# A change to a kernel

A Trainium2 kernel in raw Bass. Each change is traced through the code before it is run; then its result is given, and at the end why.

## The inputs

From the reference program:

~~~python
kernel_name = 'mk_decoder_preln_d1_seqx_r4_36b8fe'
~~~

The reference program's inputs, by name, type and shape:

~~~text
x: float32 [32, 256, 256]
ctx_768: float32 [32, 77, 192]
L0_attn_Wq: float32 [64, 256]
L0_attn_Wk: float32 [64, 256]
L0_attn_Wphi: float32 [64]
L0_attn_Wy_w: float32 [256, 256]
L0_attn_Wy_b: float32 [256]
L0_attn_We_w: float32 [256, 64]
L0_attn_We_b: float32 [256]
L0_xattn_Wq: float32 [256, 256]
L0_xattn_bq: float32 [256]
L0_xattn_Wk: float32 [192, 256]
L0_xattn_bk: float32 [256]
L0_xattn_Wv: float32 [192, 256]
L0_xattn_bv: float32 [256]
L0_xattn_Wo: float32 [256, 256]
L0_xattn_bo: float32 [256]
L0_ffn_Wr: float32 [256, 8]
L0_ffn_br: float32 [8]
L0_ffn_W1: float32 [8, 256, 512]
L0_ffn_b1: float32 [8, 512]
L0_ffn_W2: float32 [8, 512, 256]
L0_ffn_b2: float32 [8, 256]
~~~

## The kernel

This version passes the check below. Parts that the changes do not touch are left out, as marked.

~~~python
import concourse.bass as bass
from concourse import mybir
from contextlib import ExitStack
F32 = mybir.dt.float32
BF16 = mybir.dt.bfloat16
ALU = mybir.AluOpType
ACT = mybir.ActivationFunctionType
AX = mybir.AxisListType
I32 = mybir.dt.int32
B, N, C, A = 32, 256, 256, 64
CD, NK, H, D = 192, 77, 16, 16
E, F = 8, 512
P = 128
UNITS = B * N // P
PAIRS = P // 2
CHUNK = 8
STEPS = PAIRS // CHUNK
GROUPS = 4
SIDE = PAIRS // GROUPS
# ... lines 20 to 25 stand in the diff
AT_ID, AT_WEIGHT, AT_MEAN, AT_SCALE = range(C, C + 4)
ROUTE = 16 + B * N // P + TILES + 1
NO_ROW = 2.0 * B * N
EPS_RHO, EPS_DEN, EPS_LN = 1e-8, 1e-9, 1e-5
ON_POOL, ON_ACT = (2, 6), (1, 4, 7)
ON_DVE = tuple(p for p in range(CHUNK) if p not in ON_POOL + ON_ACT)
def wait(eng, sem, n):
    if isinstance(n, int) and n <= 0:
        return
    eng.wait_ge(sem, n)
def is_unit(n):
    return not isinstance(n, int) or 0 <= n < UNITS
def is_tile(t):
    return not isinstance(t, int) or 0 <= t < TILES
def is_batch(n):
    return not isinstance(n, int) or 0 <= n < B
def decoder(nc, x, ctxT, wq, wk, wphi, wy, wy_b, we, we_b, xwq, xbq, xwk, xbk, xwv, xbv, xwo, xbo,
# ... lines 43 to 46 left out
    with ExitStack() as ctx:
        def sb(name, shape, dt=F32):
            return ctx.enter_context(nc.sbuf_tensor(name, shape, dt))
# ... lines 50 to 57 stand in the diff
        eps_ln = sb("eps_ln", [P, 1])
        phi = sb("phi", [P, 1])
        selw = sb("selw", [P, SIDE, 32])
        selb = sb("selb", [3 * 32, SIDE, P], BF16)
        wq_s = sb("wq_s", [P, KC, P])
        wk_s = sb("wk_s", [P, KC, P])
        wy_s = sb("wy_s", [P, KC, C])
        we_s = sb("we_s", [P, C + 1])
        vbias = sb("vbias", [P, C])
        minus_rho = sb("minus_rho", [A, P])
        xin = sb("xin", [P, 2, C])
        xnT = sb("xnT", [P, KC, N])
# ... lines 70 to 73 left out
        k2 = sb("k2", [P, 2, N])
        q2 = sb("q2", [P, 2, 2, GROUPS, SIDE])
        vy = sb("vy", [P, 2, 2, C + 1])
        nmax = sb("nmax", [P, 1])
        ex = sb("ex", [P, N])
        rem = sb("rem", [P, N])
        parts = sb("parts", [P, 3, N], BF16)
        g3 = sb("g3", [3 * 32, 2, GROUPS, N], BF16)
        exT = sb("exT", [P, 2, P])
        ew = sb("ew", [P, 2, GROUPS, SIDE])
        ew2 = sb("ew2", [P, GROUPS, 2, SIDE])
        xres = sb("xres", [P, 2, C])
        den = sb("den", [P, 1])
        rden = sb("rden", [P, 1])
        x1 = sb("x1", [P, C])
        xwq_s = sb("xwq_s", [P, KC, C])
        xwk_s = sb("xwk_s", [CC, 2, C])
        xwv_s = sb("xwv_s", [CC, 2, C])
        xwo_s = sb("xwo_s", [P, KC, C])
        xbq_s = sb("xbq_s", [P, KC])
        xbk_s = sb("xbk_s", [P, KC])
# ... lines 95 to 97 left out
        cT = sb("cT", [CC, 2, NK])
        kT = sb("kT", [P, KC, NK])
        kbd = sb("kbd", [P, KC, H // 2, NK])
        vx = sb("vx", [NK, H, D + 1])
# ... lines 102 to 105 left out
        xn2 = sb("xn2", [P, C])
        xn2T = sb("xn2T", [P, KC, P])
        qT = sb("qT", [P, KC, P])
        hmax = sb("hmax", [P, H])
        pr = sb("pr", [P, H, NK])
        pT = sb("pT", [NK, H, P])
        hden = sb("hden", [P, H])
        att = sb("att", [P, H, D])
        attT = sb("attT", [P, KC, P])
        x1b = sb("x1b", [P, C])
        pay = sb("pay", [P, 2, ROW])
        st3 = sb("st3", [P, 6])
        sd3 = sb("sd3", [P, 1])
        xn3 = sb("xn3", [P, C])
        xn3T = sb("xn3T", [P, KC, P])
        wr_s = sb("wr_s", [P, KC, E])
        br_s = sb("br_s", [P, E])
        tri = sb("tri", [P, 2, P])
# ... lines 124 to 127 left out
        lg = sb("lg", [P, E])
# ... lines 129 to 131 left out
        oh = sb("oh", [P, E])
        base = sb("base", [P, E])
        rank = sb("rank", [P, E])
# ... lines 135 to 139 left out
        s_setup = sem("setup_vector")
        s_vb_ps = sem("vbias_psum")
        s_x_in = sem("x_loaded")
        s_ctx_in = sem("context_loaded")
# ... lines 144 to 154 left out
        s_k = sem("k_ready")
        s_vy_ps = sem("vy_in_psum")
        s_vy = sem("vy_ready")
        s_relu_dve = sem("relu_vector")
        s_relu_act = sem("relu_scalar")
        s_relu_pool = sem("relu_pool")
        s_sqrt = sem("sqrt_done")
        s_scores = sem("scores_ready")
        s_nmax = sem("negmax_ready")
        s_ex = sem("exp_ready")
# ... lines 165 to 170 left out
        s_summed = sem("pairs_summed")
        s_exT_ps = sem("exT_in_psum")
        s_exT = sem("exT_ready")
        s_ew2 = sem("ew2_ready")
        s_o_ps = sem("o_in_psum")
        s_den = sem("den_ready")
        s_rden = sem("rden_ready")
        s_x1 = sem("x1_ready")
# ... lines 179 to 182 left out
        s_xn2 = sem("ln2_rows")
        s_xn2T_ps = sem("xn2T_in_psum")
        s_xn2T = sem("xn2T_ready")
        s_qT_ps = sem("qT_in_psum")
        s_qT = sem("qT_ready")
        s_kv_ps = sem("kv_in_psum")
        s_kT = sem("kT_ready")
        s_vx = sem("vx_ready")
        s_kbd = sem("kbd_ready")
        s_xs_ps = sem("xscores_in_psum")
        s_hmax = sem("head_max_ready")
        s_sub = sem("xscores_shifted")
        s_pr = sem("probs_ready")
        s_pT_ps = sem("pT_in_psum")
        s_pT = sem("pT_ready")
        s_pv_ps = sem("pv_in_psum")
        s_hden = sem("head_den_ready")
        s_att = sem("att_ready")
        s_attT_ps = sem("attT_in_psum")
        s_attT = sem("attT_ready")
        s_x1b = sem("x1_with_bias")
        s_y_ps = sem("xattn_out_in_psum")
        s_x2 = sem("x2_ready")
# ... lines 206 to 210 left out
        s_xn3T_ps = sem("xn3T_in_psum")
        s_xn3T = sem("xn3T_ready")
        s_lg_ps = sem("logits_in_psum")
        s_lg = sem("logits_ready")
# ... lines 215 to 218 left out
        s_oh = sem("onehot_ready")
        s_rank_ps = sem("rank_in_psum")
        s_rank = sem("rank_ready")
        s_base = sem("base_moved")
# ... lines 223 to 229 left out
        stage = e[:].rearrange("p u j q n -> p (u j q n)")
# ... lines 231 to 508 left out
            return e[:, v_par, j, p, :]
# ... lines 510 to 519 stand in the diff
                wait(eng, s_q, 2 * (b + 1))
            wait(eng, s_summed, 32 * (v - 2) + 4 * j + 4)
        @block.gpsimd
        def _(pool):
            pool.wait_ge(s_const, 16 * len(consts))
# ... lines 525 to 531 stand in the diff
                        for p in ON_POOL:
                            op = nc.gpsimd.tensor_scalar(
                                pair_ap(cc % 2, j, p), k2[:, cc // 2, :], query(cc // 2, cc % 2, j, p), 0.0,
                                ALU.add, ALU.max)
                        op.then_inc(s_relu_pool, 1)
# ... lines 537 to 565 left out
        def _(act):
            act.wait_ge(s_const, 16 * len(consts))
            act.wait_ge(s_setup, SETUP)
# ... lines 569 to 582 stand in the diff
                            op = nc.scalar.activation(pair_ap(cc % 2, j, p), k2[:, cc // 2, :], ACT.Relu,
                                                      bias=query(cc // 2, cc % 2, j, p))
                        op.then_inc(s_relu_act, 1)
# ... lines 586 to 589 left out
                    if step == 6 and is_unit(v - 3):
                        act.wait_ge(s_mv3, v - 2)
                        wait(act, s_rs3, v - 3)
                        nc.scalar.activation(sd3[:], pay[:, 1 - c % 2, AT_SCALE:AT_SCALE + 1], ACT.Sqrt,
                                             bias=eps_ln[:]).then_inc(s_sd3, 1)
            def background(v, b, c, step):
                odd, last, pb = c % 2, (c + 1) % 2, c // 2
                nb = (pb + odd) % 2
                if step == 0:
                    if odd and is_batch(b + 1):
                        act.wait_ge(s_mv1, 2 * (b + 2))
                        wait(act, s_rs1, b + 1)
                        nc.scalar.activation(sd1[:], mv1[:, :, 1], ACT.Sqrt, bias=eps_ln[:]).then_inc(s_sd1, 1)
                    if is_unit(v - 1):
# ... lines 604 to 610 stand in the diff
                        nc.scalar.activation(els[:], lg[:], ACT.Exp, accum_out=sume[:]).then_inc(s_els, 1)
                    if is_unit(v - 3):
                        act.wait_ge(s_sub, 4 * (v - 2))
                        nc.scalar.activation(pr[:], pr[:], ACT.Exp, scale=D ** -0.5).then_inc(s_pr, 1)
# ... lines 615 to 629 stand in the diff
                        nc.scalar.activation(pT[:, 4 * g:4 * g + 4, :],
                                             bk[0:NK, :].rearrange("p (h q) -> p h q", h=4), ACT.Copy
# ... lines 632 to 660 stand in the diff
        @block.tensor
# ... lines 662 to 859 stand in the diff
            moe_matmuls(pe)
        @block.vector
        def _(dve):
            nc.vector.memset(eps_rho[:], EPS_RHO).then_inc(s_setup, 1)
            nc.vector.memset(eps_ln[:], EPS_LN).then_inc(s_setup, 1)
# ... lines 865 to 867 left out
            nc.vector.memset(we_s[:, C:C + 1], 0.0).then_inc(s_setup, 1)
            nc.vector.memset(ew2[:], 0.0).then_inc(s_setup, 1)
            dve.wait_ge(s_const, 16 * len(consts))
            nc.vector.tensor_scalar(selw[:].rearrange("p s m -> p (s m)"), stage[:, 0:512], phi[:], None, ALU.mult
                                    ).then_inc(s_setup, 1)
# ... lines 873 to 879 stand in the diff
            def ln1_stats(b):
# ... lines 881 to 889 left out
            def weigh(n, par, j, p):
                s, g = 2 * j + p // 4, p % 4
                if p % 2 == 0:
# ... lines 893 to 899 stand in the diff
            def slot(v, b, c):
# ... lines 901 to 907 stand in the diff
                        wait(dve, s_ew2, 2 * (n - 1))
                    for p in range(CHUNK):
                        if is_unit(n):
                            weigh(n, par, j, p)
                        if is_unit(vv) and p in ON_DVE:
# ... lines 913 to 925 left out
            def softmax(v, b, c, step, p):
                odd, last, pb = c % 2, (c + 1) % 2, c // 2
                nb = (pb + 1) % 2
                n = v - 1
                if is_unit(n):
# ... lines 931 to 937 stand in the diff
                        wait(dve, s_g3, 192 * n)
                        nc.vector.tensor_copy(parts[:, 0, :], ex[:]).then_inc(s_hi, 1)
                    if step == 0 and p == 7:
                        dve.wait_ge(s_hi, v)
                        nc.vector.tensor_tensor(rem[:], ex[:], parts[:, 0, :], ALU.subtract).then_inc(s_r1, 1)
# ... lines 943 to 949 left out
                if odd and is_batch(b + 1):
# ... lines 951 to 958 left out
                    if step == 2 and p == 7:
                        dve.wait_ge(s_q_ps, b + 2)
                        wait(dve, s_relu_act, 8 * (v - 1))
                        wait(dve, s_relu_pool, 8 * (v - 1))
                        wait(dve, s_relu_dve, 8 * (v - 1))
                        for i in range(2):
# ... lines 965 to 971 stand in the diff
                    wait(dve, s_o_ps, v - 2)
                    for i in range(2):
                        half = slice(A * i, A * i + A)
                        nc.vector.tensor_copy(ew2[half, :, i, :], ew[half, odd, :, :]).then_inc(s_ew2, 1)
            def residual(v, b, c, step, p):
                odd, pb = c % 2, c // 2
                nb = (pb + 1) % 2
                n = v - 2
                if is_unit(n):
# ... lines 981 to 987 stand in the diff
                        nc.vector.reciprocal(rden[:], den[:]).then_inc(s_rden, 1)
                    if step == 4 and p == 2:
                        dve.wait_ge(s_rden, n + 1)
# ... lines 991 to 997 stand in the diff
                        wait(dve, s_mv2, n)
                        nc.vector.bn_stats(st2[:], x1[:]).then_inc(s_st2, 1)
# ... lines 1000 to 1006 left out
                    if step == 5 and p == 1:
                        dve.wait_ge(s_rs2, n + 1)
# ... lines 1009 to 1022 stand in the diff
                n, z, w = v - 3, v - 4, v - 5
                if is_unit(n):
                    row = pay[:, 1 - odd, :]
                    if step == 6 and p == 3:
                        dve.wait_ge(s_x2, n + 1)
# ... lines 1028 to 1036 left out
                    if step == 7 and p == 4:
                        dve.wait_ge(s_rs3, n + 1)
                        wait(dve, s_xn3T_ps, n)
                        nc.vector.tensor_scalar(xn3[:], row[:, 0:C], row[:, AT_MEAN:AT_MEAN + 1],
                                                row[:, AT_SCALE:AT_SCALE + 1], ALU.subtract, ALU.mult
                                                ).then_inc(s_xn3, 1)
                if is_unit(z):
# ... lines 1044 to 1050 stand in the diff
                        nc.vector.tensor_reduce(nlmax[:], lg[:], AX.X, ALU.max, negate=True).then_inc(s_lmax, 1)
                    if step == 4 and p == 6:
                        dve.wait_ge(s_lmax, z + 1)
                        nc.vector.tensor_scalar(lg[:], lg[:], nlmax[:], None, ALU.add).then_inc(s_lsub, 1)
# ... lines 1055 to 1062 left out
                    if step == 5 and p == 4:
                        dve.wait_ge(s_kmax, z + 1)
                        wait(dve, s_pos, z)
                        wait(dve, s_rank_ps, z)
                        nc.vector.tensor_scalar(oh[:], key[:], kmax[:], None, ALU.is_equal).then_inc(s_oh, 1)
# ... lines 1068 to 1077 stand in the diff
                                                       op0=ALU.mult, op1=ALU.add, accum_out=pos[:]
# ... lines 1079 to 1087 left out
            def cross(v, b, c, step, p):
                odd, pb = c % 2, c // 2
                nb = (pb + 1) % 2
                n, late = v - 2, v - 3
# ... lines 1092 to 1120 stand in the diff
                    nc.vector.tensor_reduce(hmax[:, 4 * g:4 * g + 4], bk, AX.X, ALU.max).then_inc(s_hmax, 1)
                    dve.wait_ge(s_hmax, 4 * n + g + 1)
                    nc.vector.tensor_tensor(pr[:, 4 * g:4 * g + 4, :], bk,
                                            hmax[:, 4 * g:4 * g + 4].unsqueeze(2).to_broadcast([P, 4, NK]),
                                            ALU.subtract).then_inc(s_sub, 1)
# ... lines 1126 to 1141 left out
    half = np.arange(P) // A
    selw = (m[None, None, :] == 16 * half[:, None, None] + s[None, :, None]).astype(np.float32)
    k = np.arange(96) % 32
    selb = (k[:, None, None] == 16 * half[None, None, :] + s[None, :, None]).astype(np.float32)
# ... lines 1146 to 1177 left out
~~~

## The check

Each version is built for the chip and then run in the instruction-level simulator with its race detector on. The run must end, and the outputs must be finite and agree with the reference within bounds. A version can fail by a data race, a semaphore race, a deadlock, NaN or inf, wrong values, a read of memory that it has not written, or a refusal by the build. The simulator fills memory that was never written with NaN and refuses most reads of bytes that still belong to an earlier tile.

## Change 1, to the kernel above

~~~diff
--- before.py
+++ after.py
@@ -20,6 +20,7 @@
 KC = C // P
 CC = CD // 2
 LAG = 2
+RELU_AHEAD, SQRT_AHEAD = 2, 1
 REGION = B * N + P
 TILES = B * N // P + E
 ROW = C + 4
@@ -50,8 +51,12 @@
         def sem(name):
             return ctx.enter_context(nc.semaphore(name))
         bank = [ctx.enter_context(nc.psum_tensor(f"bank{i}", [P, 512], F32)) for i in range(8)]
-        score_bank, weight_bank = bank[0:2], bank[2:4]
-        xa, xb, sa, sb_ = bank[4], bank[5], bank[6], bank[7]
+        score_bank = [bank[0][:, N * i:N * i + N] for i in range(2)]
+        weight_bank = bank[1:5]
+        work0, work1, work2 = bank[5], bank[6], bank[7]
+        out_ps, rank_ps, logit_ps = work1[:, E:E + C + 1], work0[:, 0:2 * E], work1[:, 0:E]
+        exT_ps, xn2T_ps, y_ps = work2[:, N:2 * N], work0[:, C:2 * C], work1[:, C:2 * C]
+        k_ctx_ps, v_ctx_ps = work2[:, C:C + KC * NK], work2[0:NK, 0:C]
         e = sb("e", [P, 2, STEPS, CHUNK, N])
         ident = sb("ident", [P, P])
         eps_rho = sb("eps_rho", [P, 1])
@@ -510,10 +515,10 @@
         def query(b_par, u, j, p):
             s = 2 * j + p // GROUPS
             return q2[:, b_par, u, p % GROUPS, s:s + 1]
-        def ahead(v, b, c, step):
-            if step + 1 < STEPS:
-                return v, b, c, step + 1
-            return v + 1, (b + c % 2), (c + 1) % 4, 0
+        def ahead(v, b, c, step, by):
+            if step + by < STEPS:
+                return v, b, c, step + by
+            return v + 1, (b + c % 2), (c + 1) % 4, step + by - STEPS
         def wait_relu(eng, v, b, j):
             if j == 0:
                 wait(eng, s_k, b + 1)
@@ -525,7 +530,7 @@
             pool.wait_ge(s_setup, SETUP)
             def slot(v, b, c):
                 for step in range(STEPS):
-                    vv, bb, cc, j = ahead(v, b, c, step)
+                    vv, bb, cc, j = ahead(v, b, c, step, RELU_AHEAD)
                     if is_unit(vv):
                         wait_relu(pool, vv, bb, j)
                         take_waits(pool)
@@ -569,14 +574,15 @@
             def slot(v, b, c):
                 odd, last, pb = c % 2, (c + 1) % 2, c // 2
                 for step in range(STEPS):
-                    if is_unit(v):
-                        wait(act, s_relu_dve, 8 * v + step + 1)
-                        wait(act, s_relu_pool, 8 * v + step + 1)
-                        wait(act, s_relu_act, 8 * v + step + 1)
-                        ej = e[:, odd, step, :, :]
+                    vs, _, cs, js = ahead(v, b, c, step, SQRT_AHEAD)
+                    if is_unit(vs):
+                        wait(act, s_relu_dve, 8 * vs + js + 1)
+                        wait(act, s_relu_pool, 8 * vs + js + 1)
+                        wait(act, s_relu_act, 8 * vs + js + 1)
+                        ej = e[:, cs % 2, js, :, :]
                         nc.scalar.activation(ej, ej, ACT.Sqrt, bias=eps_rho[:]).then_inc(s_sqrt, 1)
                     background(v, b, c, step)
-                    vv, bb, cc, j = ahead(v, b, c, step)
+                    vv, bb, cc, j = ahead(v, b, c, step, RELU_AHEAD)
                     if is_unit(vv):
                         wait_relu(act, vv, bb, j)
                         for p in ON_ACT:
@@ -604,7 +610,7 @@
                         act.wait_ge(s_nmax, v)
                         wait(act, s_exT_ps, v - 1)
                         wait(act, s_split, v - 1)
-                        nc.scalar.activation(ex[:], score_bank[last][:, 0:N], ACT.Exp, bias=nmax[:]).then_inc(s_ex, 1)
+                        nc.scalar.activation(ex[:], score_bank[last], ACT.Exp, bias=nmax[:]).then_inc(s_ex, 1)
                     if is_unit(v - 5):
                         act.wait_ge(s_lsub, v - 4)
                         wait(act, s_wt, v - 5)
@@ -615,15 +621,15 @@
                 if step == 1 and odd and is_batch(b + 1):
                     act.wait_ge(s_xnT_ps, b + 2)
                     wait(act, s_vy_ps, b + 1)
-                    nc.scalar.activation(xnT[:], sa[:, :].rearrange("p (k n) -> p k n", k=KC), ACT.Copy
+                    nc.scalar.activation(xnT[:], work2[:, :].rearrange("p (k n) -> p k n", k=KC), ACT.Copy
                                          ).then_inc(s_xnT, 1)
                 if step == 1 and is_unit(v - 4):
                     act.wait_ge(s_xn3T_ps, v - 3)
                     wait(act, s_lg_ps, v - 4)
-                    nc.scalar.activation(xn3T[:], sb_[:, 0:C].rearrange("p (k n) -> p k n", k=KC), ACT.Copy
+                    nc.scalar.activation(xn3T[:], work2[:, 0:C].rearrange("p (k n) -> p k n", k=KC), ACT.Copy
                                          ).then_inc(s_xn3T, 1)
                 if step in (1, 2) and is_unit(v - 3):
-                    for i, bk in ((0, xa), (1, xb)):
+                    for i, bk in ((0, work0), (1, work1)):
                         g = 2 * (step - 1) + i
                         act.wait_ge(s_pT_ps, 4 * (v - 3) + g + 1)
                         wait(act, s_pv_ps, v - 3)
@@ -632,29 +638,29 @@
                                              ).then_inc(s_pT, 1)
                 if step == 3 and odd and is_batch(b + 1):
                     act.wait_ge(s_k_ps, b + 2)
-                    nc.scalar.activation(k2[:, nb, :], sa[:, 0:N], ACT.Copy).then_inc(s_k, 1)
+                    nc.scalar.activation(k2[:, nb, :], work2[:, 0:N], ACT.Copy).then_inc(s_k, 1)
                 if step == 4:
                     if is_unit(v - 3):
                         act.wait_ge(s_attT_ps, v - 2)
                         wait(act, s_y_ps, v - 3)
-                        nc.scalar.activation(attT[:], xb[:, 0:C].rearrange("p (k n) -> p k n", k=KC), ACT.Copy
+                        nc.scalar.activation(attT[:], work0[:, 0:C].rearrange("p (k n) -> p k n", k=KC), ACT.Copy
                                              ).then_inc(s_attT, 1)
                 if step == 5:
                     if is_unit(v - 1):
                         act.wait_ge(s_exT_ps, v)
                         wait(act, s_o_ps, v - 1)
-                        nc.scalar.activation(exT[:], sa[:, 0:N].rearrange("p (k n) -> p k n", k=2), ACT.Copy
+                        nc.scalar.activation(exT[:], exT_ps.rearrange("p (k n) -> p k n", k=2), ACT.Copy
                                              ).then_inc(s_exT, 1)
                     if is_unit(v - 2):
                         act.wait_ge(s_xn2T_ps, v - 1)
                         wait(act, s_qT_ps, v - 2)
-                        nc.scalar.activation(xn2T[:], xa[:, 0:C].rearrange("p (k n) -> p k n", k=KC), ACT.Copy
+                        nc.scalar.activation(xn2T[:], xn2T_ps.rearrange("p (k n) -> p k n", k=KC), ACT.Copy
                                              ).then_inc(s_xn2T, 1)
                 if step == 6 and is_unit(v - 2):
                     act.wait_ge(s_qT_ps, v - 1)
                     wait(act, s_xs_ps, 4 * (v - 2))
                     for k in range(KC):
-                        nc.scalar.activation(qT[:, k, :], xb[:, k * P:(k + 1) * P], ACT.Identity,
+                        nc.scalar.activation(qT[:, k, :], work1[:, k * P:(k + 1) * P], ACT.Identity,
                                              bias=xbq_s[:, k:k + 1]).then_inc(s_qT, 1)
             slots(act, slot)
             moe_gelu(act)
@@ -662,198 +668,196 @@
         def _(pe):
             pe.wait_ge(s_const, 16 * len(consts))
             pe.wait_ge(s_setup, SETUP - 2)
-            nc.tensor.matmul(xa[:, 0:C], minus_rho[:], we_s[0:A, 0:C], start=True, stop=True).then_inc(s_vb_ps, 1)
+            nc.tensor.matmul(work0[:, 0:C], minus_rho[:], we_s[0:A, 0:C], start=True, stop=True).then_inc(s_vb_ps, 1)
             pe.wait_ge(s_setup, SETUP)
             def scores(v, c, step, first):
                 for p in range(first, first + GROUPS):
                     g, s = p % GROUPS, 2 * step + p // GROUPS
-                    op = nc.tensor.matmul(score_bank[c % 2][32 * g:32 * g + 32, 0:N], selw[:, s, :],
+                    op = nc.tensor.matmul(score_bank[c % 2][32 * g:32 * g + 32, :], selw[:, s, :],
                                           e[:, c % 2, step, p, :], start=(s == 0), stop=(s == SIDE - 1),
                                           tile_position=(0, 32 * g))
                 if step == STEPS - 1 and first:
                     op.then_inc(s_scores, 1)
             def spread(n, par, j, m):
                 s, g = 2 * j + m // 2, 2 * (m % 2)
-                wait(pe, s_summed, 32 * n + 4 * j + m - 1)
-                nc.tensor.matmul(weight_bank[m % 2][:, :], selb[:, s, :], g3[:, par, g:g + 2, :],
+                wait(pe, s_summed, 32 * n + 4 * j + m - 3)
+                nc.tensor.matmul(weight_bank[m][:, :], selb[:, s, :], g3[:, par, g:g + 2, :],
                                  start=True, stop=True).then_inc(s_wb, 1)
             def slot(v, b, c):
                 odd, last = c % 2, (c + 1) % 2
                 for step in range(STEPS):
                     n, par, j = (v - 1, last, step - LAG) if step >= LAG else (v - 2, odd, step + STEPS - LAG)
-                    if is_unit(v):
-                        pe.wait_ge(s_sqrt, 8 * v + step + 1)
-                        if step == 0:
-                            wait(pe, s_ex, v - 1)
                     if is_unit(n) and j == 0:
                         pe.wait_ge(s_g3, 192 * (n + 1))
                     for m in range(4):
                         if is_unit(n):
                             spread(n, par, j, m)
                         if is_unit(v) and m % 2 == 0:
+                            if m == 0:
+                                pe.wait_ge(s_sqrt, 8 * v + step + 1)
+                                if step == 0:
+                                    wait(pe, s_ex, v - 1)
                             scores(v, c, step, 2 * m)
-                        if m == 1:
-                            cross(v, b, c, step)
+                        cross(v, b, c, step, m)
                         if m == 3:
                             self_attention(v, b, c, step)
             def self_attention(v, b, c, step):
                 odd, last, pb = c % 2, (c + 1) % 2, c // 2
-                nb = (pb + odd) % 2
                 if odd and is_batch(b + 1):
                     if step == 1:
                         pe.wait_ge(s_xn1, 2 * (b + 2))
                         wait(pe, s_exT, v - 1)
+                        wait(pe, s_vy, b + 1)
+                        wait(pe, s_sub, 4 * (v - 2))
+                        wait(pe, s_xn3T, v - 3)
                         for r in range(2):
                             for k in range(KC):
-                                op = nc.tensor.transpose(sa[:, k * N + r * P:k * N + r * P + P],
+                                op = nc.tensor.transpose(work2[:, k * N + r * P:k * N + r * P + P],
                                                          xin[:, r, k * P:(k + 1) * P], ident[:])
                         op.then_inc(s_xnT_ps, 1)
                     if step == 2:
                         pe.wait_ge(s_xnT, b + 2)
                         for k in range(KC):
-                            op = nc.tensor.matmul(sa[:, 0:N], wq_s[:, k, :], xnT[:, k, :],
+                            op = nc.tensor.matmul(work2[:, 0:N], wq_s[:, k, :], xnT[:, k, :],
                                                   start=(k == 0), stop=(k == KC - 1))
                         op.then_inc(s_q_ps, 1)
                     if step == 3:
                         pe.wait_ge(s_q, 2 * (b + 2))
                         for k in range(KC):
-                            op = nc.tensor.matmul(sa[:, 0:N], wk_s[:, k, :], xnT[:, k, :],
+                            op = nc.tensor.matmul(work2[:, 0:N], wk_s[:, k, :], xnT[:, k, :],
                                                   start=(k == 0), stop=(k == KC - 1))
                         op.then_inc(s_k_ps, 1)
                     if step == 5:
+                        pe.wait_ge(s_k, b + 2)
                         if is_unit(v - 1):
                             pe.wait_ge(s_exT, v)
-                        else:
-                            pe.wait_ge(s_k, b + 2)
                         for r in range(2):
                             for k in range(KC):
-                                op = nc.tensor.matmul(sa[:, r * C:(r + 1) * C], xnT[:, k, r * P:(r + 1) * P],
+                                op = nc.tensor.matmul(work2[:, r * C:(r + 1) * C], xnT[:, k, r * P:(r + 1) * P],
                                                       wy_s[:, k, :], start=(k == 0), stop=(k == KC - 1))
                         op.then_inc(s_vy_ps, 1)
                 if step == 0 and is_unit(v - 4):
                     pe.wait_ge(s_xn3, v - 3)
-                    wait(pe, s_sub, 4 * (v - 2) if is_unit(v - 3) else 4 * (v - 3))
+                    if is_unit(v - 3):
+                        pe.wait_ge(s_sub, 4 * (v - 3) + 2)
                     for k in range(KC):
-                        op = nc.tensor.transpose(sb_[:, k * P:(k + 1) * P], xn3[:, k * P:(k + 1) * P], ident[:])
+                        op = nc.tensor.transpose(work2[:, k * P:(k + 1) * P], xn3[:, k * P:(k + 1) * P], ident[:])
                     op.then_inc(s_xn3T_ps, 1)
+                if step == 2 and not odd and is_batch(b - 1):
+                    pe.wait_ge(s_ctx_in, 16 * b)
+                    pe.wait_ge(s_exT, v - 1)
+                    wait(pe, s_xn3T, v - 3)
+                    if is_batch(b):
+                        pe.wait_ge(s_vy, b + 1)
+                    for k in range(KC):
+                        for h in range(2):
+                            nc.tensor.matmul(k_ctx_ps[:, k * NK:(k + 1) * NK], xwk_s[:, h, k * P:(k + 1) * P],
+                                             cT[:, h, :], start=(h == 0), stop=(h == 1))
+                    for h in range(2):
+                        op = nc.tensor.matmul(v_ctx_ps, cT[:, h, :], xwv_s[:, h, :],
+                                              start=(h == 0), stop=(h == 1))
+                    op.then_inc(s_kv_ps, 1)
                 if step == 3 and is_unit(v - 2):
                     pe.wait_ge(s_ew2, 2 * (v - 1))
                     pe.wait_ge(s_exT, v - 1)
                     pe.wait_ge(s_vy, b)
-                    wait(pe, s_x1, v - 2)
-                    wait(pe, s_xn3T, v - 3)
                     vb = (pb + 1) % 2
                     for r in range(2):
-                        nc.tensor.matmul(sb_[:, 0:C + 1], exT[:, r, :], vy[:, vb, r, :],
+                        nc.tensor.matmul(out_ps, exT[:, r, :], vy[:, vb, r, :],
                                          start=(r == 0), stop=False)
-                    nc.tensor.matmul(sb_[:, 0:C + 1], ew2[:].rearrange("p g i s -> p (g i s)"), we_s[:],
+                    nc.tensor.matmul(out_ps, ew2[:].rearrange("p g i s -> p (g i s)"), we_s[:],
                                      start=False, stop=True).then_inc(s_o_ps, 1)
-                if step == 4:
-                    if is_unit(v - 1):
-                        pe.wait_ge(s_ex, v)
-                        if odd and is_batch(b + 1):
-                            pe.wait_ge(s_k, b + 2)
-                        if not odd and is_batch(b):
+                if step == 4 and is_unit(v - 1):
+                    pe.wait_ge(s_ex, v)
+                    if not odd:
+                        if is_batch(b - 1):
+                            pe.wait_ge(s_kT, 2 * b)
+                            pe.wait_ge(s_vx, b)
+                        if is_batch(b):
                             pe.wait_ge(s_vy, b + 1)
-                        for r in range(2):
-                            op = nc.tensor.transpose(sa[:, r * P:(r + 1) * P], ex[:, r * P:(r + 1) * P], ident[:])
-                        op.then_inc(s_exT_ps, 1)
-                    if not odd and is_batch(b - 1):
-                        pe.wait_ge(s_ctx_in, 16 * b)
-                        pe.wait_ge(s_x1, v - 1)
-                        for k in range(KC):
-                            for h in range(2):
-                                nc.tensor.matmul(sb_[:, k * NK:(k + 1) * NK], xwk_s[:, h, k * P:(k + 1) * P],
-                                                 cT[:, h, :], start=(h == 0), stop=(h == 1))
-                        for h in range(2):
-                            op = nc.tensor.matmul(sb_[0:NK, C:2 * C], cT[:, h, :], xwv_s[:, h, :],
-                                                  start=(h == 0), stop=(h == 1))
-                        op.then_inc(s_kv_ps, 1)
+                    for r in range(2):
+                        op = nc.tensor.transpose(exT_ps[:, r * P:(r + 1) * P], ex[:, r * P:(r + 1) * P], ident[:])
+                    op.then_inc(s_exT_ps, 1)
             def head_scores(n, g, bk):
                 k, h = g // 2, 4 * (g % 2)
                 nc.tensor.matmul(bk[:, 0:4 * NK], qT[:, k, :], kbd[:, k, h:h + 4, :], start=True, stop=True
                                  ).then_inc(s_xs_ps, 1)
-            def cross(v, b, c, step):
+            def cross(v, b, c, step, m):
                 n, late = v - 2, v - 3
                 if step == 7 and is_unit(n):
-                    pe.wait_ge(s_qT, 2 * (n + 1))
-                    pe.wait_ge(s_kbd, b)
-                    wait(pe, s_x2, n)
-                    head_scores(n, 0, xa)
-                    head_scores(n, 1, xb)
-                    if is_unit(v - 4):
-                        pe.wait_ge(s_base, v - 3)
-                        pe.wait_ge(s_rank, v - 3)
-                    wait(pe, s_exT, n + 2 if is_unit(n + 1) else n + 1)
-                    if c % 2 == 1 and is_batch(b + 1):
-                        pe.wait_ge(s_vy, b + 2)
-                    pe.wait_ge(s_x1, n + 1)
-                    if c % 2 == 0:
-                        pe.wait_ge(s_vx, b)
-                    head_scores(n, 2, sa)
-                    head_scores(n, 3, sb_)
-                if step in (1, 2) and is_unit(late):
+                    if m == 1:
+                        pe.wait_ge(s_qT, 2 * (n + 1))
+                        pe.wait_ge(s_kbd, b)
+                        wait(pe, s_x2, n)
+                        head_scores(n, 0, work1)
+                        wait(pe, s_exT, n + 2 if is_unit(n + 1) else n + 1)
+                        if c % 2 == 1 and is_batch(b + 1):
+                            pe.wait_ge(s_vy, b + 2)
+                        head_scores(n, 1, work2)
+                    if m == 2:
+                        if is_unit(v - 4):
+                            pe.wait_ge(s_base, v - 3)
+                            pe.wait_ge(s_rank, v - 3)
+                        head_scores(n, 2, work0)
+                    if m == 3:
+                        pe.wait_ge(s_sub, 4 * n + 1)
+                        head_scores(n, 3, work1)
+                if step in (1, 2) and m in (1, 2) and is_unit(late):
+                    i = m - 1
+                    g = 2 * (step - 1) + i
+                    bk = (work0, work1)[i]
                     pe.wait_ge(s_pr, late + 1)
-                    for i, bk in ((0, xa), (1, xb)):
-                        g = 2 * (step - 1) + i
-                        if step == 1:
-                            pe.wait_ge(s_sub, 4 * (late + 1))
-                        else:
-                            pe.wait_ge(s_pT, 4 * late + g - 1)
-                        for h in range(4):
-                            op = nc.tensor.transpose(bk[0:NK, h * P:(h + 1) * P], pr[:, 4 * g + h, :], ident[:])
-                        op.then_inc(s_pT_ps, 1)
-                if step == 3 and is_unit(late):
-                    pe.wait_ge(s_pT, 4 * (late + 1))
-                    pe.wait_ge(s_vx, b if c % 2 else b - 1)
-                    for h in range(H):
-                        op = nc.tensor.matmul(xa[:, h * (D + 1):(h + 1) * (D + 1)], pT[:, h, :], vx[:, h, :],
+                    if step == 2:
+                        pe.wait_ge(s_pT, 4 * late + g - 1)
+                    for h in range(4):
+                        op = nc.tensor.transpose(bk[0:NK, h * P:(h + 1) * P], pr[:, 4 * g + h, :], ident[:])
+                    op.then_inc(s_pT_ps, 1)
+                if step == 3 and m in (0, 1) and is_unit(late):
+                    if m == 0:
+                        pe.wait_ge(s_pT, 4 * (late + 1))
+                        pe.wait_ge(s_vx, b if c % 2 else b - 1)
+                    for h in range(m * H // 2, (m + 1) * H // 2):
+                        op = nc.tensor.matmul(work0[:, h * (D + 1):(h + 1) * (D + 1)], pT[:, h, :], vx[:, h, :],
                                               start=True, stop=True)
-                    op.then_inc(s_pv_ps, 1)
-                if step == 3 and is_unit(v - 4):
+                    if m == 1:
+                        op.then_inc(s_pv_ps, 1)
+                if step == 3 and m == 2 and is_unit(v - 4):
                     pe.wait_ge(s_xn3T, v - 3)
                     for k in range(KC):
-                        op = nc.tensor.matmul(xb[:, 0:E], xn3T[:, k, :], wr_s[:, k, :],
+                        op = nc.tensor.matmul(logit_ps, xn3T[:, k, :], wr_s[:, k, :],
                                               start=(k == 0), stop=(k == KC - 1))
                     op.then_inc(s_lg_ps, 1)
-                if step == 6 and is_unit(v - 4):
-                    pe.wait_ge(s_oh, v - 3)
-                    if is_unit(v - 2):
-                        pe.wait_ge(s_x1, v - 1)
-                    if c % 2 == 0 and is_batch(b - 1):
-                        pe.wait_ge(s_kT, 2 * b)
-                        pe.wait_ge(s_vx, b)
-                    for i in range(2):
-                        op = nc.tensor.matmul(sb_[:, E * i:E * i + E], tri[:, i, :], oh[:], start=True, stop=True)
-                    op.then_inc(s_rank_ps, 1)
-                if step == 4 and is_unit(late):
+                if step == 4 and m == 1 and is_unit(late):
                     pe.wait_ge(s_att, late + 1)
-                    wait(pe, s_lg, v - 3)
                     for k in range(KC):
-                        op = nc.tensor.transpose(xb[:, k * P:(k + 1) * P],
+                        op = nc.tensor.transpose(work0[:, k * P:(k + 1) * P],
                                                  att[:].rearrange("p h d -> p (h d)")[:, k * P:(k + 1) * P], ident[:])
                     op.then_inc(s_attT_ps, 1)
-                if step == 5:
+                if step == 5 and m == 1 and is_unit(n):
+                    pe.wait_ge(s_xn2, n + 1)
+                    for k in range(KC):
+                        op = nc.tensor.transpose(xn2T_ps[:, k * P:(k + 1) * P], xn2[:, k * P:(k + 1) * P], ident[:])
+                    op.then_inc(s_xn2T_ps, 1)
+                if step == 5 and m == 2 and is_unit(late):
+                    pe.wait_ge(s_attT, late + 1)
                     if is_unit(n):
-                        pe.wait_ge(s_xn2, n + 1)
-                        if is_unit(late):
-                            pe.wait_ge(s_att, late + 1)
+                        pe.wait_ge(s_x1, n + 1)
+                    for k in range(KC):
+                        op = nc.tensor.matmul(y_ps, attT[:, k, :], xwo_s[:, k, :],
+                                              start=(k == 0), stop=(k == KC - 1))
+                    op.then_inc(s_y_ps, 1)
+                if step == 6 and m == 2 and is_unit(v - 4):
+                    pe.wait_ge(s_oh, v - 3)
+                    for i in range(2):
+                        op = nc.tensor.matmul(rank_ps[:, E * i:E * i + E], tri[:, i, :], oh[:], start=True, stop=True)
+                    op.then_inc(s_rank_ps, 1)
+                if step == 6 and m == 1 and is_unit(n):
+                    pe.wait_ge(s_xn2T, n + 1)
+                    if is_unit(v - 4):
+                        pe.wait_ge(s_lg, v - 3)
+                    for i in range(2):
                         for k in range(KC):
-                            op = nc.tensor.transpose(xa[:, k * P:(k + 1) * P], xn2[:, k * P:(k + 1) * P], ident[:])
-                        op.then_inc(s_xn2T_ps, 1)
-                    if is_unit(late):
-                        pe.wait_ge(s_attT, late + 1)
-                        for k in range(KC):
-                            op = nc.tensor.matmul(xb[:, C:2 * C], attT[:, k, :], xwo_s[:, k, :],
-                                                  start=(k == 0), stop=(k == KC - 1))
-                        op.then_inc(s_y_ps, 1)
-                if step == 6 and is_unit(n):
-                    pe.wait_ge(s_xn2T, n + 1)
-                    if is_unit(late):
-                        pe.wait_ge(s_x2, late + 1)
-                    for m in range(2):
-                        for k in range(KC):
-                            op = nc.tensor.matmul(xb[:, m * P:(m + 1) * P], xwq_s[:, k, m * P:(m + 1) * P],
+                            op = nc.tensor.matmul(work1[:, i * P:(i + 1) * P], xwq_s[:, k, i * P:(i + 1) * P],
                                                   xn2T[:, k, :], start=(k == 0), stop=(k == KC - 1))
                     op.then_inc(s_qT_ps, 1)
             slots(pe, slot)
@@ -873,7 +877,7 @@
             nc.vector.tensor_copy(selb[:].rearrange("p s m -> p (s m)"), stage[0:96, 512:2560]).then_inc(s_setup, 1)
             nc.vector.tensor_copy(base[:], base0).then_inc(s_setup, 1)
             dve.wait_ge(s_vb_ps, 1)
-            nc.vector.tensor_tensor(vbias[:], xa[:, 0:C], stage[:, 2560:2816], ALU.add).then_inc(s_setup, 1)
+            nc.vector.tensor_tensor(vbias[:], work0[:, 0:C], stage[:, 2560:2816], ALU.add).then_inc(s_setup, 1)
             dve.wait_ge(s_setup, SETUP - 1)
             nc.vector.tensor_tensor(vbias[:], vbias[:], stage[:, 2816:3072], ALU.add).then_inc(s_setup, 1)
             dve.wait_ge(s_setup, SETUP)
@@ -893,7 +897,7 @@
                     dve.wait_ge(s_wb, 32 * n + 4 * j + p // 2 + 1)
                 ep = pair_ap(par, j, p)
                 op = nc.vector.tensor_tensor_reduce(
-                    out=ep, in0=ep, in1=weight_bank[p // 2 % 2][:, (p % 2) * N:(p % 2) * N + N], scale=1.0,
+                    out=ep, in0=ep, in1=weight_bank[p // 2][:, (p % 2) * N:(p % 2) * N + N], scale=1.0,
                     scalar=0.0, op0=ALU.mult, op1=ALU.add, accum_out=ew[:, par, g, s:s + 1])
                 if p % 2 == 1:
                     op.then_inc(s_summed, 1)
@@ -901,7 +905,7 @@
                 odd, last = c % 2, (c + 1) % 2
                 for step in range(STEPS):
                     n, par, j = (v - 1, last, step - LAG) if step >= LAG else (v - 2, odd, step + STEPS - LAG)
-                    vv, bb, cc, jj = ahead(v, b, c, step)
+                    vv, bb, cc, jj = ahead(v, b, c, step, RELU_AHEAD)
                     if is_unit(vv):
                         wait_relu(dve, vv, bb, jj)
                     if is_unit(n) and j == 0:
@@ -931,7 +935,7 @@
                     if step == 0 and p == 0:
                         dve.wait_ge(s_scores, v)
                         wait(dve, s_ex, n)
-                        nc.vector.tensor_reduce(nmax[:], score_bank[last][:, 0:N], AX.X, ALU.max, negate=True
+                        nc.vector.tensor_reduce(nmax[:], score_bank[last], AX.X, ALU.max, negate=True
                                                 ).then_inc(s_nmax, 1)
                     if step == 0 and p == 6:
                         dve.wait_ge(s_ex, v)
@@ -965,7 +969,7 @@
                             half = slice(A * i, A * i + A)
                             nc.vector.tensor_copy(
                                 q2[half, nb, :, :, :].rearrange("p u g s -> p (u g) s"),
-                                sa[half, 0:N].rearrange("p (w i s) -> p w i s", i=2, s=SIDE)[:, :, i, :]
+                                work2[half, 0:N].rearrange("p (w i s) -> p w i s", i=2, s=SIDE)[:, :, i, :]
                             ).then_inc(s_q, 1)
                 if step == 2 and p == 2 and is_unit(v - 2):
                     dve.wait_ge(s_summed, 32 * (v - 1))
@@ -981,7 +985,7 @@
                     if step == 4 and p == 0:
                         dve.wait_ge(s_o_ps, n + 1)
                         wait(dve, s_rden, n)
-                        nc.vector.tensor_scalar(den[:], sb_[:, C:C + 1], EPS_DEN, None, ALU.add).then_inc(s_den, 1)
+                        nc.vector.tensor_scalar(den[:], out_ps[:, C:C + 1], EPS_DEN, None, ALU.add).then_inc(s_den, 1)
                     if step == 4 and p == 1:
                         dve.wait_ge(s_den, n + 1)
                         wait(dve, s_x1, n)
@@ -991,7 +995,7 @@
                         dve.wait_ge(s_res_in, 16 * (n + 1))
                         wait(dve, s_x1b, n)
                         wait(dve, s_xn2, n)
-                        nc.vector.scalar_tensor_tensor(x1[:], sb_[:, 0:C], rden[:], xres[:, odd, :],
+                        nc.vector.scalar_tensor_tensor(x1[:], out_ps[:, 0:C], rden[:], xres[:, odd, :],
                                                        ALU.mult, ALU.add).then_inc(s_x1, 1)
                     if step == 4 and p == 3:
                         dve.wait_ge(s_x1, n + 1)
@@ -1009,14 +1013,16 @@
                         wait(dve, s_xn2T_ps, n)
                         nc.vector.tensor_scalar(xn2[:], x1[:], mv2[:, 0:1], rs2[:], ALU.subtract, ALU.mult
                                                 ).then_inc(s_xn2, 1)
-                if step == 4 and p == 7 and not odd and is_batch(b - 1):
+                if step == 3 and p == 4 and not odd and is_batch(b - 1):
                     dve.wait_ge(s_kv_ps, b)
                     wait(dve, s_kbd, b - 1)
+                    for k in range(KC):
+                        nc.vector.tensor_scalar(kT[:, k, :], k_ctx_ps[:, k * NK:(k + 1) * NK], xbk_s[:, k:k + 1],
+                                                None, ALU.add).then_inc(s_kT, 1)
+                if step == 3 and p == 7 and not odd and is_batch(b - 1):
                     wait(dve, s_pv_ps, v - 2)
-                    for k in range(KC):
-                        nc.vector.tensor_scalar(kT[:, k, :], sb_[:, k * NK:(k + 1) * NK], xbk_s[:, k:k + 1], None,
-                                                ALU.add).then_inc(s_kT, 1)
-                    nc.vector.tensor_tensor(vx[:, :, 0:D], sb_[0:NK, C:2 * C].rearrange("p (h d) -> p h d", h=H),
+                    dve.wait_ge(s_kv_ps, b)
+                    nc.vector.tensor_tensor(vx[:, :, 0:D], v_ctx_ps.rearrange("p (h d) -> p h d", h=H),
                                             xbv_s[:].rearrange("p (h d) -> p h d", h=H), ALU.add).then_inc(s_vx, 1)
             def routing(v, b, c, step, p):
                 odd = c % 2
@@ -1044,7 +1050,7 @@
                     if step == 3 and p == 7:
                         dve.wait_ge(s_lg_ps, z + 1)
                         wait(dve, s_els, z)
-                        nc.vector.tensor_tensor(lg[:], xb[:, 0:E], br_s[:], ALU.add).then_inc(s_lg, 1)
+                        nc.vector.tensor_tensor(lg[:], logit_ps, br_s[:], ALU.add).then_inc(s_lg, 1)
                     if step == 4 and p == 5:
                         dve.wait_ge(s_lg, z + 1)
                         wait(dve, s_lsub, z)
@@ -1068,10 +1074,10 @@
                     if step == 6 and p == 6:
                         dve.wait_ge(s_rank_ps, z + 1)
                         wait(dve, s_base, z)
-                        nc.vector.tensor_tensor(rank[:], sb_[:, 0:E], base[:], ALU.add).then_inc(s_rank, 1)
+                        nc.vector.tensor_tensor(rank[:], rank_ps[:, 0:E], base[:], ALU.add).then_inc(s_rank, 1)
                     if step == 6 and p == 7:
                         dve.wait_ge(s_rank, z + 1)
-                        nc.vector.tensor_tensor(base[:], sb_[:, E:2 * E], base[:], ALU.add).then_inc(s_base, 1)
+                        nc.vector.tensor_tensor(base[:], rank_ps[:, E:2 * E], base[:], ALU.add).then_inc(s_base, 1)
                     if step == 7 and p == 7:
                         wait(dve, s_posi, z)
                         nc.vector.tensor_tensor_reduce(out=rank[:], in0=oh[:], in1=rank[:], scale=1.0, scalar=0.0,
@@ -1092,29 +1098,29 @@
                 if step == 6 and p == 1 and odd and is_batch(b + 1):
                     dve.wait_ge(s_vy_ps, b + 2)
                     wait(dve, s_o_ps, v - 1)
-                    nc.vector.tensor_tensor(vy[:, nb, :, 0:C], sa[:, :].rearrange("p (r c) -> p r c", r=2),
+                    nc.vector.tensor_tensor(vy[:, nb, :, 0:C], work2[:, :].rearrange("p (r c) -> p r c", r=2),
                                             vbias[:].unsqueeze(1).to_broadcast([P, 2, C]), ALU.add).then_inc(s_vy, 1)
                 if is_unit(late):
                     if step == 3 and p == 5:
                         dve.wait_ge(s_pv_ps, late + 1)
                         wait(dve, s_att, late)
-                        pv = xa[:, 0:H * (D + 1)].rearrange("p (h d) -> p h d", h=H)
+                        pv = work0[:, 0:H * (D + 1)].rearrange("p (h d) -> p h d", h=H)
                         nc.vector.reciprocal(hden[:], pv[:, :, D]).then_inc(s_hden, 1)
                     if step == 3 and p == 6:
                         dve.wait_ge(s_hden, late + 1)
                         wait(dve, s_attT_ps, late)
-                        pv = xa[:, 0:H * (D + 1)].rearrange("p (h d) -> p h d", h=H)
+                        pv = work0[:, 0:H * (D + 1)].rearrange("p (h d) -> p h d", h=H)
                         nc.vector.tensor_tensor(att[:], pv[:, :, 0:D], hden[:].unsqueeze(2).to_broadcast([P, H, D]),
                                                 ALU.mult).then_inc(s_att, 1)
                     if step == 5 and p == 6:
                         dve.wait_ge(s_y_ps, late + 1)
                         dve.wait_ge(s_x1b, late + 1)
                         wait(dve, s_scat, 16 * (late - 1))
-                        nc.vector.tensor_tensor(pay[:, 1 - odd, 0:C], xb[:, C:2 * C], x1b[:], ALU.add
+                        nc.vector.tensor_tensor(pay[:, 1 - odd, 0:C], y_ps, x1b[:], ALU.add
                                                 ).then_inc(s_x2, 1)
                 if step == 7 and is_unit(n) and p in (2, 3, 5, 6):
                     g = (2, 3, 5, 6).index(p)
-                    bk = (xa, xb, sa, sb_)[g][:, 0:4 * NK].rearrange("p (h k) -> p h k", h=4)
+                    bk = (work1, work2, work0, work1)[g][:, 0:4 * NK].rearrange("p (h k) -> p h k", h=4)
                     dve.wait_ge(s_xs_ps, 4 * n + g + 1)
                     wait(dve, s_sub, 4 * n)
                     wait(dve, s_pT_ps, 4 * n)
~~~

### Trace

**Step 1. Hunks in order.**
- Constants: `RELU_AHEAD, SQRT_AHEAD = 2, 1`.
- Banks: both score halves sit in bank 0. `weight_bank` becomes banks 1-4, and `work0/1/2` are banks 5/6/7 with named views.
- `ahead` takes `by`; Pool, ACT and DVE relus run two steps ahead, and the ACT sqrt one.
- ACT: sources move to the new banks. xnT, xn3T, k and exT now all come from `work2`.
- PE: spreads use four banks, `cross` takes `m`, waits are reworked, and kv moves to step 2.
- DVE: sources are renamed, and kT/vx move to step 3 at p 4 and p 7.

**Step 2. Indices.** `ahead` moves v by 1, b by `c % 2` and c by 1 mod 4. With N=256 and P=128 a batch has two units. So v=1 has b=0, c=1; v=3 has b=1, c=3; v=5 has b=2, c=1. For by=2, step 5 gives j=7, step 6 gives (v+1, 0), and step 7 gives (v+1, 1). No step is skipped.

**Step 3. Do relus two ahead overwrite live `e`?** Unit v, j=0 is issued in slot v-1 at step 6. Its wait is `s_summed >= 32*(v-2)+4`, which is unit v-2's j=0, weighed in slot v-1 at step 2. For j=7, issued in slot v at step 5, the count is 32*(v-2)+32, reached in slot v at step 1. Both producers come earlier in DVE order, and the wait guards the bytes.

**Step 4. Weight banks.** `spread` m of step j waits for `32*n + 4*j + m - 3`. At n=0, j=1, m=0 that is 1, so the first pair of j=0 has been read from bank 1. At m=3 it is 4. The DVE reads `weight_bank[p // 2]`, so bank and count match.

**Step 5. `work0`.** pT group 0 follows `s_pr`, whose exp waits `s_sub >= 4*(v-2)`, so the older scores have been read. Group 2 waits for `s_pT` 4*late+1. pv (272 columns) waits for all four. attT waits for `s_att`. xn2T at 256:512 overlaps pv in 256:272, and the step 4 wait `s_att, late + 1` precedes it on PE. The rank matmul follows `s_attT`, and head scores group 2 follows `s_base`, `s_rank` and `s_xn2T`. The byte ranges are ordered.

**Step 6. `work1`.** Logits use 0:8, `out_ps` 8:265, y 256:512, q 0:256, head scores 0:308. y waits for `s_x1`. q waits for `s_xn2T`, which follows x1, and for `s_lg`. Group 0 waits for `s_qT` and for `s_x2, n`, which counts y of unit v-3. Group 3 waits for `s_sub, 4*n + 1`. Overlapping bytes are covered here too.

**Step 7. Bank sharing at disjoint columns.** PE writes one half of bank 0 for unit v after `s_ex >= v-1`. Meanwhile DVE takes nmax, and ACT the exp, of unit v-1 from the other half; that exp raises `s_ex` to v. Nothing orders these accesses. The Trainium skill's PSUM page says two engines on one bank and quadrant collide even at disjoint columns. The lost `s_x2` wait before q in `work1` is of the same kind. This is a hazard on the chip; whether the race detector works by bank or by bytes is not shown. It stays open as a rival finding.

**Step 8. `work2`, the xn3T write.** At step 0, m=3, PE transposes xn3 into columns 0:256. If v-3 is a unit it first waits for `s_sub >= 4*(v-3)+2`, so group 1 of unit v-3 has been read. It increments `s_xn3T_ps`, reaching v-3 in slot v. For v=4 that is 1, for v=5 it is 2.

**Step 9. `work2`, the xnT write.** At step 1 in odd slots with a next batch, PE now has these waits before its transposes:
`wait(pe, s_vy, b + 1)`, `wait(pe, s_sub, 4 * (v - 2))`, `wait(pe, s_xn3T, v - 3)`.
The last keeps the xn3T bytes until ACT has copied them. Which ACT instruction supplies that count, and what precedes it?

ACT's step 1 code is, in order:
1. `if step == 1 and odd and is_batch(b + 1):` then `act.wait_ge(s_xnT_ps, b + 2)` and the xnT copy.
2. `if step == 1 and is_unit(v - 4):` then `act.wait_ge(s_xn3T_ps, v - 3)` and the xn3T copy, which increments `s_xn3T`.

The copy in item 2 is the printed producer of `s_xn3T`, one increment per slot with v-4 a unit.

**Step 10. By hand.**
- v=1: the PE wait has count -2 and is skipped.
- v=3: the count is 0 and is skipped. ACT has no xn3T copy. PE writes xnT, ACT copies it, both go on.
- v=4: c is even, so there is no xnT. PE transposes xn3 of unit 0, and ACT's copy raises `s_xn3T` to 1. The even kv block's wait, `s_xn3T >= 1`, is met because ACT has no xnT wait in front in this slot.
- v=5: b=2, c=1, and `is_batch(3)` holds since B=32. PE at step 0 writes xn3T of unit 1, so `s_xn3T_ps`=2. PE at step 1 waits for `s_xn3T >= 2`; the semaphore is 1. The second increment is ACT's xn3T copy in slot 5. ACT first meets `wait_ge(s_xnT_ps, 4)`. That semaphore rises once per batch through the PE transposes, and the fourth belongs to batch 3, whose transposes stand behind the PE wait.

PE waits for ACT's second instruction, while ACT waits for PE's next group. The ACT queue is strict FIFO and its waits stand in program order, so the xn3T copy cannot pass the xnT wait.

**Step 11. Can counts come from elsewhere?** For `s_xnT_ps`, the `b + 2` wait at b=2 needs 4. Slots v=1 and v=3 wait for 2 and 3, and the opening batch gives 1, so the fourth is exactly this one. If the count were already ahead, the earlier copies would not track their batches. For `s_xn3T`, PE's logits wait `s_xn3T, v - 3` in step 3 uses the same numbering, and ACT cannot copy unit 1 before `s_xn3T_ps` is 2. No slack of one exists. The old program had no such PE wait, because xnT lived in `sa` and xn3T in `sb_`; the merger into bank 7 created the ring.

**Step 12. Remaining places.** exT at 256:512 in even slots waits for `s_kT` and `s_vx`, while k at 0:256 is disjoint. vy waits for `s_k` and `s_exT`. The kv block at v=4 needs `s_ctx_in`, `s_exT >= 3` and `s_vy >= 3`, all from earlier slots. vx at step 3, p 7 waits for `s_pv_ps, v - 2`, produced by PE at step 3, m=1; the spreads before it need sums from earlier pairs only. No second ring appears.

**Step 13. Weighing.** The ring in slot 5 closes on every schedule, whatever the timing. The bank sharing of step 7 would be met sooner if the detector counts whole banks, but the printed code does not settle that. The forecast is a hang: PE at `s_xn3T >= 2` and ACT at `s_xnT_ps >= 4`, with the other engines stopping behind them.

Verdict before the run: it deadlocks (chance of passing: 3 in 100).

### Result

The version failed with a data race.

~~~text
PsumBankConflict: PSUM bank conflict (core 0): PE WRITE(bank0) and the earlier DVE READ(bank0) both use PSUM bank 0, partitions 0-31, and nothing orders them: the earlier instruction is DVE instruction #58 and engine PE is only synchronized with DVE instructions through #49.
Prior Instruction I-9443 : DVE TensorReduce wait:S[scores_ready]>=1 out=[dt.float32@nmax_set:[[1, 128], [1, 1]]] in=[dt.float32@bank0_set:[[512, 128], [1, 256]]] op=AluOpType.max axis=AxisListType.X negate=True  update:S[negmax_ready]++1
Current Instruction I-4020 :  PE Matmult wait:S[sqrt_done]>=9 out=[dt.float32@bank0_set+256:[[512, 32], [1, 256]]] in=[dt.float32@e_set+16384:[[32768, 128], [1, 256]], dt.float32@selw_set:[[512, 128], [1, 32]]] start_tensor_calc=True stop_tensor_calc=False tile_size=(128, 32) tile_position=(0, 0) 
~~~

## Trying a fix

Step 7 found it: I-4020 (`sqrt_done` >= 9: unit 1, step 0) writes `bank0` while I-9443 (`scores_ready` >= 1) reads unit 0. PE needs `s_ex >= v`. Its lost-wait slip recurs for `s_x2`, `s_lg`, `s_k`, `s_attT`; step 10's ring needs ACT's copies swapped.

~~~diff
--- before.py
+++ after.py
@@ -603,8 +603,4 @@
                 nb = (pb + odd) % 2
                 if step == 0:
-                    if odd and is_batch(b + 1):
-                        act.wait_ge(s_mv1, 2 * (b + 2))
-                        wait(act, s_rs1, b + 1)
-                        nc.scalar.activation(sd1[:], mv1[:, :, 1], ACT.Sqrt, bias=eps_ln[:]).then_inc(s_sd1, 1)
                     if is_unit(v - 1):
                         act.wait_ge(s_nmax, v)
@@ -612,4 +608,8 @@
                         wait(act, s_split, v - 1)
                         nc.scalar.activation(ex[:], score_bank[last], ACT.Exp, bias=nmax[:]).then_inc(s_ex, 1)
+                    if odd and is_batch(b + 1):
+                        act.wait_ge(s_mv1, 2 * (b + 2))
+                        wait(act, s_rs1, b + 1)
+                        nc.scalar.activation(sd1[:], mv1[:, :, 1], ACT.Sqrt, bias=eps_ln[:]).then_inc(s_sd1, 1)
                     if is_unit(v - 5):
                         act.wait_ge(s_lsub, v - 4)
@@ -619,4 +619,9 @@
                         act.wait_ge(s_sub, 4 * (v - 2))
                         nc.scalar.activation(pr[:], pr[:], ACT.Exp, scale=D ** -0.5).then_inc(s_pr, 1)
+                if step == 1 and is_unit(v - 4):
+                    act.wait_ge(s_xn3T_ps, v - 3)
+                    wait(act, s_lg_ps, v - 4)
+                    nc.scalar.activation(xn3T[:], work2[:, 0:C].rearrange("p (k n) -> p k n", k=KC), ACT.Copy
+                                         ).then_inc(s_xn3T, 1)
                 if step == 1 and odd and is_batch(b + 1):
                     act.wait_ge(s_xnT_ps, b + 2)
@@ -624,9 +629,4 @@
                     nc.scalar.activation(xnT[:], work2[:, :].rearrange("p (k n) -> p k n", k=KC), ACT.Copy
                                          ).then_inc(s_xnT, 1)
-                if step == 1 and is_unit(v - 4):
-                    act.wait_ge(s_xn3T_ps, v - 3)
-                    wait(act, s_lg_ps, v - 4)
-                    nc.scalar.activation(xn3T[:], work2[:, 0:C].rearrange("p (k n) -> p k n", k=KC), ACT.Copy
-                                         ).then_inc(s_xn3T, 1)
                 if step in (1, 2) and is_unit(v - 3):
                     for i, bk in ((0, work0), (1, work1)):
@@ -697,5 +697,5 @@
                                 pe.wait_ge(s_sqrt, 8 * v + step + 1)
                                 if step == 0:
-                                    wait(pe, s_ex, v - 1)
+                                    wait(pe, s_ex, v)
                             scores(v, c, step, 2 * m)
                         cross(v, b, c, step, m)
@@ -758,4 +758,6 @@
                                               start=(h == 0), stop=(h == 1))
                     op.then_inc(s_kv_ps, 1)
+                if step == 3 and is_unit(v - 4):
+                    pe.wait_ge(s_lg, v - 3)
                 if step == 3 and is_unit(v - 2):
                     pe.wait_ge(s_ew2, 2 * (v - 1))
@@ -770,4 +772,6 @@
                 if step == 4 and is_unit(v - 1):
                     pe.wait_ge(s_ex, v)
+                    if odd and is_batch(b + 1):
+                        pe.wait_ge(s_k, b + 2)
                     if not odd:
                         if is_batch(b - 1):
@@ -836,4 +840,6 @@
                 if step == 5 and m == 1 and is_unit(n):
                     pe.wait_ge(s_xn2, n + 1)
+                    if is_unit(late):
+                        pe.wait_ge(s_attT, late + 1)
                     for k in range(KC):
                         op = nc.tensor.transpose(xn2T_ps[:, k * P:(k + 1) * P], xn2[:, k * P:(k + 1) * P], ident[:])
@@ -854,4 +860,6 @@
                 if step == 6 and m == 1 and is_unit(n):
                     pe.wait_ge(s_xn2T, n + 1)
+                    if is_unit(late):
+                        pe.wait_ge(s_x2, late + 1)
                     if is_unit(v - 4):
                         pe.wait_ge(s_lg, v - 3)
~~~

`s_ex >= v` follows both reads of the old half, since the exp waits for `s_nmax`. ACT's exp now precedes its `s_mv1` wait, so that PE's new wait cannot depend on a left-out DVE place. The added waits put each printed work-bank reader before PE's next write, and xn3T before xnT opens the ring. Each producer printed needs only spreads that PE has issued. The left-out mixture-of-experts tail, which may share these banks, is the main risk; passing is more likely than not. Chance of passing: 77 in 100.

The patched version passed the check.

The pass confirms that the patched lines leave no fault the check catches; it was not run on a chip, and no hunk was tested alone. The patch cures the bank 0 fault, giving up the overlap of PE's first scores with the previous unit's maximum and exp. "Lost-wait" is wrong for `s_attT`: the change dropped no such wait, it moved attT into xn2T's bank. Nor does it fit bank 0, where the wait stayed and its count was one too low, or `s_lg`: the wait dropped there stood before the attT transposes in `xb`, while `out_ps` needs one because it newly shares the logits' bank. Putting the exp before `s_mv1` guards against some left-out lines, but not all: the exp still waits for `s_split`, whose producer is left out.

## Why change 1 failed

The Trainium skill's PSUM page decides the case: two engines conflict by bank and quadrant, even at disjoint columns. Before the change, `score_bank = bank[0:2]` gave each parity its own bank, so waiting for the exp of unit v-2 was enough.

The second rule is that an engine's waits stand in program order: a copy that PE waits for may not stand on ACT behind a wait that only PE's later work can meet.

A chip would be harmed whenever the accesses overlap: that page measures a collision error and mostly wrong data in the colliding read, at disjoint columns too.

The trace in hindsight. Step 7 had the fault, down to bank and engines, but left it open because "whether the race detector works by bank or by bytes is not shown", and step 13 ranked the ring in slot 5 above it. The PSUM rule just cited makes it a conflict in slot 1, four slots sooner.

The ring recounts correctly, but the run stopped before it, so it was never seen. The patched version puts the xn3T copy first on ACT and so lacks it.

Steps 5, 6 and 12 ended on byte ranges and called them covered. By bank the printed lines leave gaps:
- In `work0`, no printed PE wait puts ACT's read of attT before the xn2T transposes; only left-out lines could order it.
- In `work1`, the q matmuls may write while DVE still reads `y_ps`, since `s_x2, late + 1` was dropped; step 7 noted this against step 6. `out_ps` may be written while DVE still reads the logits.
- In `work2`, step 12 let exT pass because k is "disjoint", but the change drops the `s_k, b + 2` wait before the exT transposes in odd slots.

The patched version adds a wait at each of these places.

To carry over. When a change packs two PSUM buffers used by different engines into one bank, recheck every wait by bank and quadrant, not by bytes; a count that was right for alternating banks can be one unit too low. Rank such a conflict by the slot in which it first occurs.
